# A change to a kernel

A Trainium2 kernel in raw Bass. Each change is traced through the code before it is run; then its result is given, and at the end why.

## The inputs

From the reference program:

~~~python
kernel_name = 'mk_flamingo_gated_d1_seqx_r8_330a80'
~~~

The reference program's inputs, by name, type and shape:

~~~text
x: float32 [8, 128, 128]
ctx_1024: float32 [8, 128, 128]
g_xattn: float32 [1]
g_ffn: float32 [1]
L0_xattn_Wq: float32 [128, 128]
L0_xattn_Wk: float32 [128, 128]
L0_xattn_Wv: float32 [128, 128]
L0_xattn_Wo: float32 [128, 128]
L0_ffn_ln_gamma: float32 [128]
L0_ffn_ln_beta: float32 [128]
L0_ffn_router_w: float32 [8, 128]
L0_ffn_gate_up_w: float32 [8, 768, 128]
L0_ffn_down_w: float32 [8, 128, 384]
L0_ffn_shared_gate_up_w: float32 [256, 128]
L0_ffn_shared_down_w: float32 [128, 128]
~~~

## The kernel

This version passes the check below. Parts that the changes do not touch are left out, as marked.

~~~python
import concourse.bass as bass
from concourse import mybir
from contextlib import ExitStack
B, T, D = 8, 128, 128
H, HD = 16, 8
SETS, ROWS = 4, 4
COPIES = 3
E, F = 8, 384
FC = F // T
SF = 128
PAIRS = 2 * B * T
TILES = PAIRS // T + E - 1
TT = TILES + 1
HALF = B * T // 2
UNITS = SETS * B
EPS = 1e-5
GU, DN = 2 * F, FC * D
CREDIT = 16
SKIP = 4096.0
WQ, WK, WV, WO, WSG, WSU, WSD, WR = 0, 128, 256, 384, 512, 640, 768, 896
WSMALL = WR + E
C_ID, C_LT, C_CM, C_SL, C_TL = 0, 128, 256, 384, 512
C_LQ, C_LK, C_EW, C_J, C_PK, C_TK, C_ON = 536, 537, 538, 546, 554, 570, 586
CONST = 588
def gated_layer(nc, x_h, ctxT_h, vec_h, wsmall_h, wgu_h, wdn_h, const_h, out_h):
    f32, f32r, bf16, i32 = mybir.dt.float32, mybir.dt.float32r, mybir.dt.bfloat16, mybir.dt.int32
    ALU, ACT, AX = mybir.AluOpType, mybir.ActivationFunctionType, mybir.AxisListType.X
    ctx = ExitStack()
    with ctx:
        def sb(name, shape, dt=f32):
            return ctx.enter_context(nc.sbuf_tensor(name, shape, dt))
        def sem(name):
            return ctx.enter_context(nc.semaphore(name))
        norm_d = nc.dram_tensor("norm_d", (B * T, D), f32, kind="Internal").ap()
        y_d = nc.dram_tensor("y_d", (PAIRS, D), f32, kind="Internal").ap()
        X = sb("X", [T, B * D])
        cT = sb("cT", [D, 2, T])
        vec = sb("vec", [T, 2 * D + 2])
        wsm = sb("wsm", [D, WSMALL])
        wstk = sb("wstk", [D, 2, SETS, 4 * 32])
        cst = sb("cst", [T, CONST])
        identb = sb("identb", [T, T], bf16)
        ltb = sb("ltb", [T, T], bf16)
        maskb = sb("maskb", [T, SETS, T], bf16)
        onesb = sb("onesb", [T, T], bf16)
        onesr = sb("onesr", [T, T], f32r)
        slotb = sb("slotb", [T, T], bf16)
        tg = sb("tg", [T, 2])
        st1 = sb("st1", [T, B, 6])
# ... lines 50 to 53 left out
        xn = sb("xn", [T, 2, D])
        xT = sb("xT", [D, T])
        tq = sb("tq", [T, SETS, T], f32r)
        tk = sb("tk", [T, SETS, T], f32r)
        qS = sb("qS", [T, 2, SETS, T], f32r)
        kS = sb("kS", [T, 2, SETS, ROWS, T], f32r)
        V = sb("V", [T, 2, H, HD + 1])
        nm = sb("nm", [T, 4, SETS])
        R = sb("R", [T, 2, SETS, T], f32r)
        P = sb("P", [T, 4, SETS, T])
        rec = sb("rec", [T, H])
        att = sb("att", [T, D])
        aT = sb("aT", [D, T])
        X2 = sb("X2", [T, B * D])
        x2 = sb("x2", [T, 2, D])
        st2 = sb("st2", [T, 2, 6])
        mv2 = sb("mv2", [T, 2, 2])
        ve2 = sb("ve2", [T, 2])
        r2 = sb("r2", [T, 2])
        ng = sb("ng", [T, D])
        nr = sb("nr", [T, 2, D])
        NT = sb("NT", [D, B * T])
        wst = sb("wst", [D, 2, GU])
        WH = sb("WH", [D, E * GU], f32r)
        WL = sb("WL", [D, E * GU], f32r)
        WD = sb("WD", [D, E * DN])
# ... lines 80 to 85 left out
        M = sb("M", [T, 2, B, E])
# ... lines 87 to 92 left out
        base = sb("base", [T, E])
# ... lines 94 to 117 left out
        XG = sb("XG", [T, 4, D])
# ... lines 119 to 123 left out
        Y = sb("Y", [T, 2, D])
        YG = sb("YG", [T, B, 2, D])
        out_sb = sb("out_sb", [T, B, D])
        bank = [ctx.enter_context(nc.psum_tensor(f"bank{n}", [128, 512], f32)) for n in range(8)]
        Sb, Tb, Ob, Qb, Kb, Mi = bank[0:2], bank[2:4], bank[4], bank[5], bank[6], bank[7]
        def sems(name, n):
            return [sem(f"{name}{m}") for m in range(n)]
        ld_small, ld_const, ld_vec, ld_d = (sem("ld_" + n) for n in ("small", "const", "vec", "d"))
        ld_x, ld_c, ld_w, st_n, ld_y = (sems(n, 2) for n in ("ld_x", "ld_c", "ld_w", "st_n", "ld_y"))
        pe_S, pe_T, pe_PV, v_max, p_R, p_mask, a_exp = (
            sems(n, SETS) for n in ("pe_S", "pe_T", "pe_PV", "v_max", "p_R", "p_mask", "a_exp"))
        pe_xT, pe_q, pe_k, pe_v, pe_aT, pe_wo, pe_nT = (sem("pe_" + n) for n in ("xT", "q", "k", "v", "aT", "wo", "nT"))
        v_xn, v_q, v_k, v_rec, v_att, v_x2, v_st2, v_mv2, v_ve2, v_ng, v_n, v_wl = (
            sem("v_" + n) for n in ("xn", "q", "k", "rec", "att", "x2", "st2", "mv2", "ve2", "ng", "n", "wl"))
        a_xT, a_tq, a_tk, a_v, a_aT, a_nT, a_x2, a_wh = (
            sem("a_" + n) for n in ("xT", "tq", "tk", "v", "aT", "nT", "x2", "wh"))
        p_r2 = sem("p_r2")
        v_setup, v_st1, v_ve1, p_set, p_r1, a_tg = (sem(n) for n in ("v_setup", "v_st1", "v_ve1", "p_set", "p_r1", "a_tg"))
        pe_lg, pe_rank, pe_tab, v_rt, a_ex, a_e2, v_ready = (
            sem(n) for n in ("pe_lg", "pe_rank", "pe_tab", "v_rt", "a_ex", "a_e2", "v_ready"))
        pe_sgu, pe_sy, a_ss, v_sh, v_x3 = (sem(n) for n in ("pe_sgu", "pe_sy", "a_ss", "v_sh", "v_x3"))
# ... lines 145 to 147 left out
        p_go, v_go = sem("p_go"), sem("v_go")
        v_f1, v_out, st_o = sem("v_f1"), sem("v_out"), sem("st_o")
        block = ctx.enter_context(nc.Block())
        def done(eng, list_, n, m, by=1):
            q, m = divmod(m, 4)
            if not isinstance(n, int) or n + q >= 0:
                eng.wait_ge(list_[m], (n + (q + 1)) * by)
        def unit_done(eng, list_, i, w):
            q, m = divmod(w, SETS)
            if not isinstance(i, int) or i + q >= 0:
                eng.wait_ge(list_[m], i + (q + 1))
        def seq_done(eng, s, i, c):
            if not isinstance(i, int) or i + c >= 0:
                eng.wait_ge(s, i + (c + 1))
        def load_done(eng, list_, i, c):
            q, m = divmod(c, 2)
            eng.wait_ge(list_[m], i * 8 + 16 * (q + 1))
        def has(i, c):
            return not isinstance(i, int) or 0 <= i + c < B
        def seq(b):
            return bass.ds(b * T, T)
        def over_pairs(eng, body):
            body(0)
            with eng.Fori(2, B - 3, 2) as i:
                body(i)
            body(B - 2)
        def over_tiles(eng, step):
            last = (TILES - 3) // 4
            for m in range(4):
                step(0, m)
            with eng.Fori(1, last) as n:
                for m in range(4):
                    step(n, m)
            for k in range(4 * last, TILES + 2):
                step(k // 4, k % 4)
        def tile_in(n, m):
            return not isinstance(n, int) or 0 <= 4 * n + m < TILES
        @block.sync
        def _(sp):
            def load_x(h):
                bs = slice(h * B // 2, (h + 1) * B // 2)
                sp.dma_start(X[:, :].rearrange("p (b d) -> p b d", b=B)[:, bs, :],
                             x_h.rearrange("(b p) d -> p b d", b=B)[:, bs, :]).then_inc(ld_x[h], 16)
            def load_c(b, c):
                sp.dma_start(cT[:, c, :], ctxT_h[:, seq(b)]).then_inc(ld_c[c], 16)
            def load_w(e, c):
                sp.dma_start(wst[:, c, :], wgu_h[bass.ds(e * D, D), :]).then_inc(ld_w[c], 16)
# ... lines 195 to 197 left out
            load_x(1)
            sp.dma_start(wsm[:, :], wsmall_h).then_inc(ld_small, 16)
            sp.dma_start(cst[:, :], const_h).then_inc(ld_const, 16)
            load_c(0, 0)
            load_c(1, 1)
            sp.dma_start(vec[:, :], vec_h.to_broadcast((T, 2 * D + 2))).then_inc(ld_vec, 16)
            load_w(0, 0)
            load_w(1, 1)
            sp.dma_start(WD[:, :], wdn_h).then_inc(ld_d, 16)
            def pair(i):
                for c in range(2):
                    b = i + c
                    if has(i, c + 2):
                        seq_done(sp, pe_v, i, c)
                        load_c(b + 2, c)
                    if has(i, c - 2):
                        seq_done(sp, v_n, i, c - 2)
                        sp.dma_start(norm_d[seq(b - 2), :], nr[:, c, :]).then_inc(st_n[c], 16)
                    if has(i, c + 2):
                        seq_done(sp, a_wh, i, c)
                        seq_done(sp, v_wl, i, c)
                        load_w(b + 2, c)
            over_pairs(sp, pair)
            for c in range(2):
                seq_done(sp, v_n, B - 2, c)
                sp.dma_start(norm_d[seq(B - 2 + c), :], nr[:, c, :]).then_inc(st_n[c], 16)
            for m in range(4):
                sp.wait_ge(sca[m], 16 * len(range(m, TILES, 4)))
            yv = y_d.rearrange("(b p k) d -> p b (k d)", b=B, k=2)
            for h in range(2):
                bs = slice(h * B // 2, (h + 1) * B // 2)
                sp.dma_start(YG[:, bs, :, :].rearrange("p b k d -> p b (k d)"), yv[:, bs, :]).then_inc(ld_y[h], 16)
            for h in range(2):
                bs = slice(h * B // 2, (h + 1) * B // 2)
                sp.wait_ge(v_out, (h + 1) * B // 2)
                sp.dma_start(out_h.rearrange("(b p) d -> p b d", b=B)[:, bs, :], out_sb[:, bs, :]).then_inc(st_o, 16)
            sp.wait_ge(st_o, 32)
        @block.gpsimd
        def _(pool):
            pool.memset(mhalf[:, :], -0.5).then_inc(p_set, 1)
            for c in range(2):
                pool.memset(kS[:, c].bitcast(f32), 0.0).then_inc(p_set, 1)
            pool.memset(V[:, :, :, HD:HD + 1], 1.0).then_inc(p_set, 1)
            pool.memset(Mb[:, B, :], 0.0).then_inc(p_set, 1)
            pool.wait_ge(p_set, 1)
            pool.wait_ge(v_ve1, 1)
            pool.tensor_tensor(r1[:, :], ve1[:, :], mhalf[:, :], ALU.pow).then_inc(p_r1, 1)
            def diag(i, w):
                unit_done(pool, v_max, i, w)
                unit_done(pool, pe_T, i, w - 2)
                pool.sem_inc(p_go, 1)
                pool.affine_select(out=R[:, w % 2], in_=nm[:, w % 4, :].unsqueeze(2).to_broadcast((T, ROWS, T)),
                                   pattern=[[0, ROWS], [-1, T]], compare_op=ALU.is_equal, fill=0.0, base=0,
                                   channel_multiplier=1).then_inc(p_R[w % 4], 1)
            def causal(i, w):
                unit_done(pool, a_exp, i, w)
                pool.sem_inc(p_go, 1)
                pool.affine_select(out=P[:, w % 4], in_=P[:, w % 4], pattern=[[0, ROWS], [1, T]],
                                   compare_op=ALU.is_ge, fill=0.0, base=0, channel_multiplier=-1).then_inc(p_mask[w % 4], 1)
            def rstd2(i, c):
                seq_done(pool, v_ve2, i, c)
                pool.tensor_tensor(r2[:, c % 2:c % 2 + 1], ve2[:, c % 2:c % 2 + 1], mhalf[:, 0:1], ALU.pow).then_inc(p_r2, 1)
            diag(0, 0)
            def pair(i):
                for w in range(8):
                    c, s = divmod(w, SETS)
                    if has(i, (w + 1) // SETS):
                        diag(i, w + 1)
                    if not isinstance(i, int) or 4 * i + w >= 1:
                        causal(i, w - 1)
                    if s == 0 and has(i, c - 2):
                        rstd2(i, c - 2)
            over_pairs(pool, pair)
            causal(B - 2, 7)
            rstd2(B - 2, 0)
            rstd2(B - 2, 1)
            pool.wait_ge(v_ready, 1)
            for c in range(2):
                pool.wait_ge(st_n[c], CREDIT + 16 * B // 2)
            def gather(n, m):
                done(pool, v_gi, n, m)
                done(pool, pe_gT, n, m - 4)
                pool.sem_inc(p_go, 1)
                pool.indirect_dma_start(XG[:, m % 4, :], None, norm_d, bass.IndirectOffsetOnAxis(gring[:, m % 4:m % 4 + 1], 0),
                                        bounds_check=B * T - 1, oob_is_err=False).then_inc(gat[m % 4], 16)
            def scatter(n, m):
                done(pool, v_si, n, m)
                done(pool, a_y, n, m)
                pool.sem_inc(p_go, 1)
                pool.indirect_dma_start(y_d, bass.IndirectOffsetOnAxis(sring[:, m % 2:m % 2 + 1], 0), Y[:, m % 2, :], None,
                                        bounds_check=PAIRS - 1, oob_is_err=False).then_inc(sca[m % 4], 16)
            for m in range(3):
                gather(0, m)
            def step(n, m):
                if tile_in(n, m + 3):
                    gather(n, m + 3)
                if tile_in(n, m - 2):
                    scatter(n, m - 2)
            over_tiles(pool, step)
        @block.scalar
        def _(act):
# ... lines 299 to 301 left out
            def x_out(i, c):
                seq_done(act, pe_xT, i, c)
                seq_done(act, pe_q, i, c - 1)
                act.activation(xT[:, :], Mi[:, 0:T], ACT.Copy).then_inc(a_xT, 1)
            def qkv(i, c):
                seq_done(act, pe_q, i, c)
                seq_done(act, v_q, i, c - 1)
                act.activation(tq[:, :, :], Qb[:, :].rearrange("p (s t) -> p s t", s=SETS), ACT.Copy,
                               scale=cst[:, C_LQ:C_LQ + 1]).then_inc(a_tq, 1)
                seq_done(act, pe_k, i, c)
                seq_done(act, v_k, i, c - 1)
                act.activation(tk[:, :, :], Kb[:, :].rearrange("p (s t) -> p s t", s=SETS), ACT.Copy,
                               scale=cst[:, C_LK:C_LK + 1]).then_inc(a_tk, 1)
                seq_done(act, pe_v, i, c)
                unit_done(act, pe_PV, i, SETS * (c - 1) - 1)
                act.activation(V[:, c % 2, :, 0:HD], Mi[:, 0:D].rearrange("p (h e) -> p h e", h=H), ACT.Copy)\
                   .then_inc(a_v, 1)
            def expo(i, w):
                unit_done(act, pe_T, i, w)
                unit_done(act, pe_PV, i, w - 4)
                act.activation(P[:, w % 4], Tb[w % 2][:, :].rearrange("p (j t) -> p j t", j=ROWS), ACT.Exp,
                               scale=HD ** -0.5).then_inc(a_exp[w % 4], 1)
            def att_out(i, c):
                seq_done(act, pe_aT, i, c)
                seq_done(act, pe_wo, i, c - 1)
                act.activation(aT[:, :], Mi[:, 0:T], ACT.Copy).then_inc(a_aT, 1)
            def keep(i, c):
                seq_done(act, v_x2, i, c)
                act.activation(X2[:, seq(i + c)], x2[:, c % 2, :], ACT.Copy).then_inc(a_x2, 1)
            def n_out(i, c):
                seq_done(act, pe_nT, i, c)
                act.activation(NT[:, seq(i + c)], Qb[:, 0:T], ACT.Copy).then_inc(a_nT, 1)
            def w_hi(i, c):
                load_done(act, ld_w, i, c)
                act.activation(WH[:, bass.ds((i + c) * GU, GU)], wst[:, c, :], ACT.Copy).then_inc(a_wh, 1)
            x_out(0, 0)
            qkv(0, 0)
            def pair(i):
                for w in range(8):
                    c, s = divmod(w, SETS)
                    if s == 0 and has(i, c + 1):
                        x_out(i, c + 1)
                    if s == 1 and has(i, c + 1):
                        qkv(i, c + 1)
                    if s == 2 and has(i, c - 2):
                        keep(i, c - 2)
                    if s == 3 and has(i, c - 1):
                        att_out(i, c - 1)
                    if s == 3 and has(i, c - 2):
                        n_out(i, c - 2)
                    expo(i, w)
                    if s == 2:
                        w_hi(i, c)
            over_pairs(act, pair)
            last = B - 2
            att_out(last, 1)
            keep(last, 0)
            n_out(last, 0)
            keep(last, 1)
            n_out(last, 1)
            act.wait_ge(v_rt, 2)
            act.activation(ex[:, :, :], lg[:, :, :], ACT.Exp).then_inc(a_ex, 1)
            act.wait_ge(v_rt, V_DP)
            act.activation(col["e2"][:, :], col["dp"][:, :], ACT.Exp).then_inc(a_e2, 1)
            for h in range(2):
                act.wait_ge(pe_sgu, 2 * h + 1)
                act.activation(sS[:, h * HALF:(h + 1) * HALF], bank[3 + h][:, :], ACT.Silu).then_inc(a_ss, 1)
            def tok_hi(n, m):
                done(act, pe_gT, n, m)
                done(act, pe_gu, n, m - 2)
                act.activation(gTh[:, m % 2, :], bank[4][:, 0:T], ACT.Copy).then_inc(a_gh[m % 4], 1)
            tok_hi(0, 0)
            def step(n, m):
                if tile_in(n, m - 1):
                    done(act, pe_hT, n, m - 1)
                    done(act, pe_y, n, m - 3)
                    act.activation(hT[:, (m - 1) % 2, :], bank[5 + (m - 1) % 2][:, 0:F], ACT.Copy).then_inc(a_hT[(m - 1) % 4], 1)
                if tile_in(n, m + 1):
                    tok_hi(n, m + 1)
                if tile_in(n, m - 2):
                    done(act, pe_y, n, m - 2)
                    done(act, sca, n, m - 4, 16)
                    act.activation(Y[:, m % 2, :], bank[7][:, 0:D], ACT.Copy).then_inc(a_y[(m - 2) % 4], 1)
                if tile_in(n, m):
                    done(act, pe_gu, n, m)
                    done(act, v_h, n, m - 2)
                    act.activation(gS[:, m % 2, :], bank[m % 2][:, 0:F], ACT.Silu).then_inc(a_s[m % 4], 1)
            over_tiles(act, step)
        @block.vector
        def _(dve):
# ... lines 392 to 398 left out
            dve.wait_ge(v_st1, 2 * B)
            dve.tensor_scalar(ve1[:, :], mv1[:, :, 1], EPS, None, ALU.add).then_inc(v_ve1, 1)
            for n in range(2):
                dve.memset(wstk[:, n], 0.0).then_inc(v_setup, 1)
            dve.wait_ge(ld_small, 16)
            dve.wait_ge(v_setup, 2)
            for n, o in ((0, WQ), (1, WK)):
                for r in range(COPIES):
                    d = wstk[:, n].rearrange("p s (j r e) -> p (s j) r e", j=ROWS, e=HD)
                    dve.tensor_copy(d[:, :, r, :], wsm[:, o:o + D].rearrange("p (h e) -> p h e", e=HD)).then_inc(v_setup, 1)
            dve.wait_ge(ld_const, 16)
            for dst, src in ((identb[:, :], C_ID), (ltb[:, :], C_LT), (slotb[:, :], C_SL)):
                dve.tensor_copy(dst, cst[:, src:src + T]).then_inc(v_setup, 1)
            dve.tensor_copy(maskb[:, :, :], cst[:, C_CM:C_CM + T].unsqueeze(1).to_broadcast((T, SETS, T))).then_inc(v_setup, 1)
            dve.tensor_copy(onesr[:, :], cst[:, C_ON:C_ON + 1].to_broadcast((T, T))).then_inc(v_setup, 1)
            dve.tensor_copy(onesb[:, :], cst[:, C_ON:C_ON + 1].to_broadcast((T, T))).then_inc(v_setup, 1)
            def normalise(i, c):
                seq_done(dve, pe_xT, i, c - 2)
                b = i + c
                dve.tensor_scalar(xn[:, c % 2, :], X[:, seq(b)], mv1[:, bass.ds(b, 1), 0], r1[:, bass.ds(b, 1)],
                                  ALU.subtract, ALU.mult).then_inc(v_xn, 1)
            def stack(i, c):
                seq_done(dve, a_tq, i, c)
                unit_done(dve, pe_T, i, SETS * (c - 1) - 1)
                dve.tensor_tensor(qS[:, c % 2], Qb[:, :].rearrange("p (s t) -> p s t", s=SETS), tq[:, :, :].bitcast(f32),
                                  ALU.subtract).then_inc(v_q, 1)
                seq_done(dve, a_tk, i, c)
                for j in range(ROWS):
                    r = slice(32 * j, 32 * j + 32)
                    last = dve.tensor_tensor(kS[r, c % 2, :, j, :], Kb[r, :].rearrange("p (s t) -> p s t", s=SETS),
                                             tk[r, :, :].bitcast(f32), ALU.subtract)
                last.then_inc(v_k, 1)
            def negmax(i, w):
                unit_done(dve, pe_S, i, w)
                unit_done(dve, p_R, i, w - 4)
                dve.tensor_reduce(nm[:, w % 4, :], Sb[w % 2][:, :].rearrange("p (j t) -> p j t", j=ROWS), AX, ALU.max,
                                  negate=True).then_inc(v_max[w % 4], 1)
            def weigh(i, c):
                o = Ob[:, 0:H * (HD + 1)].rearrange("p (h e) -> p h e", h=H)
                unit_done(dve, pe_PV, i, SETS * c + SETS - 1)
                dve.reciprocal(rec[:, :], o[:, :, HD]).then_inc(v_rec, 1)
                seq_done(dve, v_rec, i, c)
                seq_done(dve, pe_aT, i, c - 1)
                dve.tensor_tensor(att[:, :].rearrange("p (h e) -> p h e", h=H), o[:, :, 0:HD],
                                  rec[:, :].unsqueeze(2).to_broadcast((T, H, HD)), ALU.mult).then_inc(v_att, 1)
            def residual(i, c):
                b = i + c
                seq_done(dve, pe_wo, i, c)
                dve.scalar_tensor_tensor(x2[:, c % 2, :], Mi[:, 0:D], tg[:, 0:1], X[:, seq(b)], ALU.mult,
                                         ALU.add).then_inc(v_x2, 1)
                seq_done(dve, v_x2, i, c)
                dve.bn_stats(st2[:, c % 2, :], x2[:, c % 2, :]).then_inc(v_st2, 1)
                seq_done(dve, v_st2, i, c)
                dve.sem_inc(v_go, 1)
                dve.bn_aggr(mv2[:, c % 2, :], st2[:, c % 2, :]).then_inc(v_mv2, 1)
                seq_done(dve, v_mv2, i, c)
                dve.tensor_scalar(ve2[:, c % 2:c % 2 + 1], mv2[:, c % 2, 1:2], 1.0 + EPS, EPS * EPS, ALU.mult,
                                  ALU.add).then_inc(v_ve2, 1)
            def normed(i, c):
                q, m = divmod(c, 2)
                dve.wait_ge(st_n[m], i * 8 + 16 * (q + 1))
                dve.scalar_tensor_tensor(ng[:, :], x2[:, c % 2, :], mv2[:, c % 2, 0:1], vec[:, 0:D], ALU.subtract,
                                         ALU.mult).then_inc(v_ng, 1)
                seq_done(dve, v_ng, i, c)
                seq_done(dve, p_r2, i, c)
                dve.scalar_tensor_tensor(nr[:, c % 2, :], ng[:, :], r2[:, c % 2:c % 2 + 1], vec[:, D:2 * D], ALU.mult,
                                         ALU.add).then_inc(v_n, 1)
            def w_lo(i, c):
                e = bass.ds((i + c) * GU, GU)
                seq_done(dve, a_wh, i, c)
                dve.tensor_tensor(WL[:, e], wst[:, c, :], WH[:, e].bitcast(f32), ALU.subtract).then_inc(v_wl, 1)
            dve.wait_ge(p_r1, 1)
            normalise(0, 0)
            normalise(0, 1)
# ... lines 473 to 476 left out
            def pair(i):
                for w in range(8):
                    c, s = divmod(w, SETS)
                    if has(i, (w + 1) // SETS):
                        negmax(i, w + 1)
                    if s == 0 and has(i, c - 2):
                        residual(i, c - 2)
                    if s == 1 and has(i, c + 1):
                        stack(i, c + 1)
                    if s == 1 and has(i, c - 2):
                        normed(i, c - 2)
                    if s == 2 and has(i, c - 1):
                        weigh(i, c - 1)
                    if s == 2 and has(i, c + 2):
                        normalise(i, c + 2)
                    if s == 3:
                        w_lo(i, c)
            over_pairs(dve, pair)
            last = B - 2
            residual(last, 0)
# ... lines 497 to 501 left out
            def link(ins):
                steps[0] += 1
                ins.then_inc(v_rt, 1)
                dve.wait_ge(v_rt, steps[0])
            def wide(a):
                return a.unsqueeze(2).to_broadcast((T, B, E))
# ... lines 508 to 571 left out
            for h in range(2):
                hs = slice(h * HALF, (h + 1) * HALF)
                dve.wait_ge(a_ss, h + 1)
                dve.wait_ge(pe_sgu, 2 * h + 2)
                dve.tensor_tensor(sH[:, hs], sS[:, hs], bank[5 + h][:, :], ALU.mult).then_inc(v_sh, 1)
            for h in range(2):
                hs = slice(h * HALF, (h + 1) * HALF)
                dve.wait_ge(pe_sy, h + 1)
                dve.scalar_tensor_tensor(X2[:, hs], bank[h][:, :], tg[:, 1:2], X2[:, hs], ALU.mult, ALU.add).then_inc(v_x3, 1)
            def tok_lo(n, m):
                done(dve, a_gh, n, m)
                done(dve, pe_gu, n, m - 2)
                dve.tensor_tensor(gTl[:, m % 2, :], bank[4][:, 0:T], gTh[:, m % 2, :].bitcast(f32),
                                  ALU.subtract).then_inc(v_gl[m % 4], 1)
            def in_indices(n, m):
                done(dve, gat, n, m - 4, 16)
                dve.tensor_copy(gring[:, m % 4:m % 4 + 1], gtok[:, bass.ds(4 * n + m, 1)]).then_inc(v_gi[m % 4], 1)
            def out_indices(n, m):
                done(dve, sca, n, m - 2, 16)
                dve.tensor_copy(sring[:, m % 2:m % 2 + 1], sidx[:, bass.ds(4 * n + m, 1)]).then_inc(v_si[m % 4], 1)
# ... lines 592 to 594 left out
            def step(n, m):
                if tile_in(n, m + 3):
                    in_indices(n, m + 3)
                if tile_in(n, m - 2):
                    out_indices(n, m - 2)
                if tile_in(n, m + 1):
                    tok_lo(n, m + 1)
                if tile_in(n, m):
                    done(dve, a_s, n, m)
                    done(dve, pe_hT, n, m - 2)
                    dve.tensor_tensor(gH[:, m % 2, :], gS[:, m % 2, :], bank[2 + m % 2][:, 0:F], ALU.mult).then_inc(v_h[m % 4], 1)
# ... lines 606 to 621 left out
        def _(pe):
            ident = cst[:, C_ID:C_ID + T]
            def x_T(i, c):
                seq_done(pe, v_xn, i, c)
                seq_done(pe, a_v, i, c - 1)
                seq_done(pe, v_x2, i, c - 3)
                pe.transpose(Mi[:, 0:T], xn[:, c % 2, :], ident).then_inc(pe_xT, 1)
            def qkv(i, c):
                seq_done(pe, a_xT, i, c)
                for s in range(SETS):
                    last = pe.matmul(Qb[:, s * T:(s + 1) * T], wstk[:, 0, s, :], xT[:, :], start=True, stop=True)
                last.then_inc(pe_q, 1)
                load_done(pe, ld_c, i, c)
                seq_done(pe, v_k, i, c - 1)
                for s in range(SETS):
                    last = pe.matmul(Kb[:, s * T:(s + 1) * T], wstk[:, 1, s, :], cT[:, c % 2, :], start=True, stop=True)
                last.then_inc(pe_k, 1)
                pe.matmul(Mi[:, 0:D], cT[:, c % 2, :], wsm[:, WV:WV + D], start=True, stop=True).then_inc(pe_v, 1)
            def scores(i, w):
                c, s = divmod(w, SETS)
                if s == 0:
                    seq_done(pe, v_q, i, c)
                    seq_done(pe, v_k, i, c)
                unit_done(pe, v_max, i, w - 2)
                pe.matmul(Sb[w % 2][:, :], identb[:, :], maskb[:, :, :].rearrange("p s t -> p (s t)"), start=True, stop=False)
                pe.matmul(Sb[w % 2][:, :], qS[:, c % 2, s, :], kS[:, c % 2, s].rearrange("p j t -> p (j t)"), start=False,
                          stop=True).then_inc(pe_S[w % 4], 1)
            def scores_T(i, w):
                c, s = divmod(w, SETS)
                unit_done(pe, a_exp, i, w - 2)
                for j in range(ROWS):
                    pe.matmul(Tb[w % 2][:, j * T:(j + 1) * T], kS[:, c % 2, s, j, :], qS[:, c % 2, s, :], start=(j == 0), stop=False)
                unit_done(pe, p_R, i, w)
                pe.matmul(Tb[w % 2][:, :], onesr[:, :], R[:, w % 2].rearrange("p j t -> p (j t)"), start=False,
                          stop=True).then_inc(pe_T[w % 4], 1)
            def values(i, w):
                c, s = divmod(w, SETS)
                unit_done(pe, p_mask, i, w)
                if s == 0:
                    seq_done(pe, a_v, i, c)
                    seq_done(pe, v_att, i, c - 1)
                for j in range(ROWS):
                    h = ROWS * s + j
                    last = pe.matmul(Ob[:, h * (HD + 1):(h + 1) * (HD + 1)], P[:, w % 4, j, :], V[:, c % 2, h, :],
                                     start=(s == 0 and j == 0), stop=(s == SETS - 1 and j == ROWS - 1))
                last.then_inc(pe_PV[w % 4], 1)
            def att_T(i, c):
                seq_done(pe, v_att, i, c)
                pe.transpose(Mi[:, 0:T], att[:, :], ident).then_inc(pe_aT, 1)
            def out_proj(i, c):
                seq_done(pe, a_aT, i, c)
                pe.matmul(Mi[:, 0:D], aT[:, :], wsm[:, WO:WO + D], start=True, stop=True).then_inc(pe_wo, 1)
            def n_T(i, c):
                seq_done(pe, v_n, i, c)
                pe.transpose(Qb[:, 0:T], nr[:, c % 2, :], ident).then_inc(pe_nT, 1)
            pe.wait_ge(v_setup, 2 + 2 * COPIES + 6)
            x_T(0, 0)
            qkv(0, 0)
            pe.wait_ge(p_set, 4)
            scores(0, 0)
            def pair(i):
                for w in range(8):
                    c, s = divmod(w, SETS)
                    if has(i, (w + 1) // SETS):
                        scores(i, w + 1)
                    if not isinstance(i, int) or 4 * i + w >= 2:
                        values(i, w - 2)
                    if s == 0 and has(i, c + 1):
                        x_T(i, c + 1)
                    if s == 1 and has(i, c + 1):
                        qkv(i, c + 1)
                    if s == 3 and has(i, c - 2):
                        seq_done(pe, v_q, i, c + 1 if has(i, c + 1) else c)
                        n_T(i, c - 2)
                    scores_T(i, w)
                    if s == 2 and has(i, c - 1):
                        seq_done(pe, a_v, i, c + 1 if has(i, c + 1) else c)
                        att_T(i, c - 1)
                    if s == 3 and has(i, c - 1):
                        out_proj(i, c - 1)
            over_pairs(pe, pair)
            last = B - 2
            values(last, 6)
            values(last, 7)
            seq_done(pe, v_x2, last, 0)
            att_T(last, 1)
# ... lines 708 to 711 left out
            for b in range(B):
                pe.wait_ge(a_nT, b + 1)
                mm = pe.matmul(bank[0][:, b * E:(b + 1) * E], NT[:, b * T:(b + 1) * T], wsm[:, WR:WR + E], start=(b == 0),
                               stop=(b == B - 1))
# ... lines 716 to 737 left out
            def tok_T(n, m):
                done(pe, gat, n, m, 16)
                done(pe, v_gl, n, m - 1)
                pe.transpose(bank[4][:, 0:T], XG[:, m % 4, :], ident).then_inc(pe_gT[m % 4], 1)
            pe.wait_ge(v_x3, 2)
            pe.wait_ge(ld_d, 16)
            for c in range(2):
                pe.wait_ge(v_wl, E // 2)
            tok_T(0, 0)
            def step(n, m):
                k = 4 * n + m
                if tile_in(n, m):
                    e = pe.value_load(goff[0:1, bass.ds(k, 1)], min_val=0, max_val=(E - 1) * GU)
                    done(pe, a_gh, n, m)
                    done(pe, v_gl, n, m)
                    done(pe, a_s, n, m - 2)
                    done(pe, v_h, n, m - 2)
                    gh, gl = gTh[:, m % 2, :], gTl[:, m % 2, :]
                    for o, bk in ((0, bank[m % 2]), (F, bank[2 + m % 2])):
                        w = bass.ds(e + o, F)
                        pe.matmul(bk[:, 0:F], gh, WH[:, w], start=True, stop=False)
                        pe.matmul(bk[:, 0:F], gl, WH[:, w], start=False, stop=False)
                        last = pe.matmul(bk[:, 0:F], gh, WL[:, w], start=False, stop=True)
                    last.then_inc(pe_gu[m % 4], 1)
                if tile_in(n, m - 1):
                    done(pe, v_h, n, m - 1)
                    done(pe, a_hT, n, m - 3)
                    for f in range(FC):
                        last = pe.transpose(bank[5 + (m - 1) % 2][:, f * T:(f + 1) * T], gH[:, (m - 1) % 2, f * T:(f + 1) * T], ident)
                    last.then_inc(pe_hT[(m - 1) % 4], 1)
                if tile_in(n, m + 1):
                    tok_T(n, m + 1)
                if tile_in(n, m - 2):
                    e = pe.value_load(doff[0:1, bass.ds(k - 2, 1)], min_val=0, max_val=(E - 1) * DN)
                    done(pe, a_hT, n, m - 2)
                    done(pe, a_y, n, m - 3)
                    for f in range(FC):
                        last = pe.matmul(bank[7][:, 0:D], hT[:, m % 2, f * T:(f + 1) * T], WD[:, bass.ds(e + f * D, D)],
                                         start=(f == 0), stop=(f == FC - 1))
                    last.then_inc(pe_y[(m - 2) % 4], 1)
            over_tiles(pe, step)
V_MB = 5 + 5 + 6 + 1
V_DP = V_MB + 1
V_BV = V_DP + 6 + 3 + 4 + 2 + 2
def kernel(**inputs):
# ... lines 783 to 800 left out
    const[:, C_TK:C_TK + 2 * B] = 2 * T * _np.tile(_np.arange(B), 2)
# ... lines 802 to 817 left out
    for name, v in arrays.items():
        ins["in_" + name] = _np.ascontiguousarray(v)
        args.append(nc.dram_tensor("in_" + name, v.shape, _mybir.dt.from_np(v.dtype), kind="ExternalInput").ap())
    args.append(nc.dram_tensor("out", (B * T, D), _mybir.dt.float32, kind="ExternalOutput").ap())
# ... lines 822 to 825 left out
~~~

## The check

Each version is built for the chip and then run in the instruction-level simulator with its race detector on. The run must end, and the outputs must be finite and agree with the reference within bounds. A version can fail by a data race, a semaphore race, a deadlock, NaN or inf, wrong values, a read of memory that it has not written, or a refusal by the build. The simulator fills memory that was never written with NaN and refuses most reads of bytes that still belong to an earlier tile.

## Change 1, to the kernel above

~~~diff
--- before.py
+++ after.py
@@ -43,7 +43,6 @@
         ltb = sb("ltb", [T, T], bf16)
         maskb = sb("maskb", [T, SETS, T], bf16)
         onesb = sb("onesb", [T, T], bf16)
-        onesr = sb("onesr", [T, T], f32r)
         slotb = sb("slotb", [T, T], bf16)
         tg = sb("tg", [T, 2])
         st1 = sb("st1", [T, B, 6])
@@ -57,10 +56,11 @@
         tk = sb("tk", [T, SETS, T], f32r)
         qS = sb("qS", [T, 2, SETS, T], f32r)
         kS = sb("kS", [T, 2, SETS, ROWS, T], f32r)
+        kC = sb("kC", [T, SETS, T], f32r)
         V = sb("V", [T, 2, H, HD + 1])
         nm = sb("nm", [T, 4, SETS])
-        R = sb("R", [T, 2, SETS, T], f32r)
-        P = sb("P", [T, 4, SETS, T])
+        P = sb("P", [T, 2, ROWS, T])
+        PT = sb("PT", [T, 2, ROWS, T])
         rec = sb("rec", [T, H])
         att = sb("att", [T, D])
         aT = sb("aT", [D, T])
@@ -129,15 +129,14 @@
         def sems(name, n):
             return [sem(f"{name}{m}") for m in range(n)]
         ld_small, ld_const, ld_vec, ld_d = (sem("ld_" + n) for n in ("small", "const", "vec", "d"))
-        ld_x, ld_c, ld_w, st_n, ld_y = (sems(n, 2) for n in ("ld_x", "ld_c", "ld_w", "st_n", "ld_y"))
-        pe_S, pe_T, pe_PV, v_max, p_R, p_mask, a_exp = (
-            sems(n, SETS) for n in ("pe_S", "pe_T", "pe_PV", "v_max", "p_R", "p_mask", "a_exp"))
+        ld_x, ld_c, ld_w, st_k, st_n, ld_y = (sems(n, 2) for n in ("ld_x", "ld_c", "ld_w", "st_k", "st_n", "ld_y"))
+        pe_S, pe_T, pe_PV, v_max, a_exp, a_PT = (sems(n, SETS) for n in ("pe_S", "pe_T", "pe_PV", "v_max", "a_exp", "a_PT"))
         pe_xT, pe_q, pe_k, pe_v, pe_aT, pe_wo, pe_nT = (sem("pe_" + n) for n in ("xT", "q", "k", "v", "aT", "wo", "nT"))
-        v_xn, v_q, v_k, v_rec, v_att, v_x2, v_st2, v_mv2, v_ve2, v_ng, v_n, v_wl = (
-            sem("v_" + n) for n in ("xn", "q", "k", "rec", "att", "x2", "st2", "mv2", "ve2", "ng", "n", "wl"))
-        a_xT, a_tq, a_tk, a_v, a_aT, a_nT, a_x2, a_wh = (
-            sem("a_" + n) for n in ("xT", "tq", "tk", "v", "aT", "nT", "x2", "wh"))
-        p_r2 = sem("p_r2")
+        v_xn, v_q, v_kc, v_k, v_rec, v_att, v_x2, v_st2, v_mv2, v_ve2, v_ng, v_n = (
+            sem("v_" + n) for n in ("xn", "q", "kc", "k", "rec", "att", "x2", "st2", "mv2", "ve2", "ng", "n"))
+        a_xT, a_tq, a_tk, a_v, a_aT, a_nT, a_wh = (
+            sem("a_" + n) for n in ("xT", "tq", "tk", "v", "aT", "nT", "wh"))
+        p_r2, p_x2, p_wl = (sem("p_" + n) for n in ("r2", "x2", "wl"))
         v_setup, v_st1, v_ve1, p_set, p_r1, a_tg = (sem(n) for n in ("v_setup", "v_st1", "v_ve1", "p_set", "p_r1", "a_tg"))
         pe_lg, pe_rank, pe_tab, v_rt, a_ex, a_e2, v_ready = (
             sem(n) for n in ("pe_lg", "pe_rank", "pe_tab", "v_rt", "a_ex", "a_e2", "v_ready"))
@@ -159,9 +158,9 @@
         def seq_done(eng, s, i, c):
             if not isinstance(i, int) or i + c >= 0:
                 eng.wait_ge(s, i + (c + 1))
-        def load_done(eng, list_, i, c):
+        def load_done(eng, list_, i, c, by=1):
             q, m = divmod(c, 2)
-            eng.wait_ge(list_[m], i * 8 + 16 * (q + 1))
+            eng.wait_ge(list_[m], i * (8 * by) + 16 * by * (q + 1))
         def has(i, c):
             return not isinstance(i, int) or 0 <= i + c < B
         def seq(b):
@@ -204,9 +203,18 @@
             load_w(0, 0)
             load_w(1, 1)
             sp.dma_start(WD[:, :], wdn_h).then_inc(ld_d, 16)
+            def stack(i, c):
+                seq_done(sp, v_kc, i, c)
+                unit_done(sp, pe_S, i, SETS * (c - 1) - 1)
+                for j in (2, 3):
+                    r = slice(32 * j, 32 * j + 32)
+                    sp.dma_start(kS[r, c % 2, :, j, :].bitcast(f32), kC[r, :, :].bitcast(f32)).then_inc(st_k[c % 2], 16)
+            stack(0, 0)
             def pair(i):
                 for c in range(2):
                     b = i + c
+                    if has(i, c + 1):
+                        stack(i, c + 1)
                     if has(i, c + 2):
                         seq_done(sp, pe_v, i, c)
                         load_c(b + 2, c)
@@ -215,7 +223,7 @@
                         sp.dma_start(norm_d[seq(b - 2), :], nr[:, c, :]).then_inc(st_n[c], 16)
                     if has(i, c + 2):
                         seq_done(sp, a_wh, i, c)
-                        seq_done(sp, v_wl, i, c)
+                        seq_done(sp, p_wl, i, c)
                         load_w(b + 2, c)
             over_pairs(sp, pair)
             for c in range(2):
@@ -242,35 +250,29 @@
             pool.wait_ge(p_set, 1)
             pool.wait_ge(v_ve1, 1)
             pool.tensor_tensor(r1[:, :], ve1[:, :], mhalf[:, :], ALU.pow).then_inc(p_r1, 1)
-            def diag(i, w):
-                unit_done(pool, v_max, i, w)
-                unit_done(pool, pe_T, i, w - 2)
-                pool.sem_inc(p_go, 1)
-                pool.affine_select(out=R[:, w % 2], in_=nm[:, w % 4, :].unsqueeze(2).to_broadcast((T, ROWS, T)),
-                                   pattern=[[0, ROWS], [-1, T]], compare_op=ALU.is_equal, fill=0.0, base=0,
-                                   channel_multiplier=1).then_inc(p_R[w % 4], 1)
-            def causal(i, w):
-                unit_done(pool, a_exp, i, w)
-                pool.sem_inc(p_go, 1)
-                pool.affine_select(out=P[:, w % 4], in_=P[:, w % 4], pattern=[[0, ROWS], [1, T]],
-                                   compare_op=ALU.is_ge, fill=0.0, base=0, channel_multiplier=-1).then_inc(p_mask[w % 4], 1)
             def rstd2(i, c):
                 seq_done(pool, v_ve2, i, c)
                 pool.tensor_tensor(r2[:, c % 2:c % 2 + 1], ve2[:, c % 2:c % 2 + 1], mhalf[:, 0:1], ALU.pow).then_inc(p_r2, 1)
-            diag(0, 0)
+            def keep(i, c):
+                seq_done(pool, v_x2, i, c)
+                pool.sem_inc(p_go, 1)
+                pool.tensor_copy(X2[:, seq(i + c)], x2[:, c % 2, :]).then_inc(p_x2, 1)
+            def w_lo(i, c):
+                e = bass.ds((i + c) * GU, GU)
+                seq_done(pool, a_wh, i, c)
+                pool.sem_inc(p_go, 1)
+                pool.tensor_tensor(WL[:, e], wst[:, c, :], WH[:, e].bitcast(f32), ALU.subtract).then_inc(p_wl, 1)
             def pair(i):
-                for w in range(8):
-                    c, s = divmod(w, SETS)
-                    if has(i, (w + 1) // SETS):
-                        diag(i, w + 1)
-                    if not isinstance(i, int) or 4 * i + w >= 1:
-                        causal(i, w - 1)
-                    if s == 0 and has(i, c - 2):
+                for c in range(2):
+                    if has(i, c - 2):
                         rstd2(i, c - 2)
+                    if has(i, c - 2):
+                        keep(i, c - 2)
+                    w_lo(i, c)
             over_pairs(pool, pair)
-            causal(B - 2, 7)
-            rstd2(B - 2, 0)
-            rstd2(B - 2, 1)
+            for c in range(2):
+                rstd2(B - 2, c)
+                keep(B - 2, c)
             pool.wait_ge(v_ready, 1)
             for c in range(2):
                 pool.wait_ge(st_n[c], CREDIT + 16 * B // 2)
@@ -309,7 +311,7 @@
                 act.activation(tq[:, :, :], Qb[:, :].rearrange("p (s t) -> p s t", s=SETS), ACT.Copy,
                                scale=cst[:, C_LQ:C_LQ + 1]).then_inc(a_tq, 1)
                 seq_done(act, pe_k, i, c)
-                seq_done(act, v_k, i, c - 1)
+                seq_done(act, v_kc, i, c - 1)
                 act.activation(tk[:, :, :], Kb[:, :].rearrange("p (s t) -> p s t", s=SETS), ACT.Copy,
                                scale=cst[:, C_LK:C_LK + 1]).then_inc(a_tk, 1)
                 seq_done(act, pe_v, i, c)
@@ -317,17 +319,21 @@
                 act.activation(V[:, c % 2, :, 0:HD], Mi[:, 0:D].rearrange("p (h e) -> p h e", h=H), ACT.Copy)\
                    .then_inc(a_v, 1)
             def expo(i, w):
+                unit_done(act, v_max, i, w)
+                unit_done(act, pe_T, i, w - 2)
+                for j in range(ROWS):
+                    last = act.activation(P[:, w % 2, j, :], Sb[w % 2][:, j * T:(j + 1) * T], ACT.Exp,
+                                          bias=nm[:, w % 4, j:j + 1])
+                last.then_inc(a_exp[w % 4], 1)
+            def p_out(i, w):
                 unit_done(act, pe_T, i, w)
-                unit_done(act, pe_PV, i, w - 4)
-                act.activation(P[:, w % 4], Tb[w % 2][:, :].rearrange("p (j t) -> p j t", j=ROWS), ACT.Exp,
-                               scale=HD ** -0.5).then_inc(a_exp[w % 4], 1)
+                unit_done(act, pe_PV, i, w - 2)
+                act.activation(PT[:, w % 2], Tb[w % 2][:, :].rearrange("p (j t) -> p j t", j=ROWS), ACT.Copy)\
+                   .then_inc(a_PT[w % 4], 1)
             def att_out(i, c):
                 seq_done(act, pe_aT, i, c)
                 seq_done(act, pe_wo, i, c - 1)
                 act.activation(aT[:, :], Mi[:, 0:T], ACT.Copy).then_inc(a_aT, 1)
-            def keep(i, c):
-                seq_done(act, v_x2, i, c)
-                act.activation(X2[:, seq(i + c)], x2[:, c % 2, :], ACT.Copy).then_inc(a_x2, 1)
             def n_out(i, c):
                 seq_done(act, pe_nT, i, c)
                 act.activation(NT[:, seq(i + c)], Qb[:, 0:T], ACT.Copy).then_inc(a_nT, 1)
@@ -339,25 +345,24 @@
             def pair(i):
                 for w in range(8):
                     c, s = divmod(w, SETS)
+                    expo(i, w)
                     if s == 0 and has(i, c + 1):
                         x_out(i, c + 1)
+                    if not isinstance(i, int) or 4 * i + w >= 1:
+                        p_out(i, w - 1)
                     if s == 1 and has(i, c + 1):
                         qkv(i, c + 1)
-                    if s == 2 and has(i, c - 2):
-                        keep(i, c - 2)
+                    if s == 2:
+                        w_hi(i, c)
                     if s == 3 and has(i, c - 1):
                         att_out(i, c - 1)
                     if s == 3 and has(i, c - 2):
                         n_out(i, c - 2)
-                    expo(i, w)
-                    if s == 2:
-                        w_hi(i, c)
             over_pairs(act, pair)
             last = B - 2
+            p_out(last, 7)
             att_out(last, 1)
-            keep(last, 0)
             n_out(last, 0)
-            keep(last, 1)
             n_out(last, 1)
             act.wait_ge(v_rt, 2)
             act.activation(ex[:, :, :], lg[:, :, :], ACT.Exp).then_inc(a_ex, 1)
@@ -405,12 +410,12 @@
             for n, o in ((0, WQ), (1, WK)):
                 for r in range(COPIES):
                     d = wstk[:, n].rearrange("p s (j r e) -> p (s j) r e", j=ROWS, e=HD)
-                    dve.tensor_copy(d[:, :, r, :], wsm[:, o:o + D].rearrange("p (h e) -> p h e", e=HD)).then_inc(v_setup, 1)
+                    dve.tensor_scalar(d[:, :, r, :], wsm[:, o:o + D].rearrange("p (h e) -> p h e", e=HD),
+                                      HD ** -0.5 if n == 0 else 1.0, None, ALU.mult).then_inc(v_setup, 1)
             dve.wait_ge(ld_const, 16)
             for dst, src in ((identb[:, :], C_ID), (ltb[:, :], C_LT), (slotb[:, :], C_SL)):
                 dve.tensor_copy(dst, cst[:, src:src + T]).then_inc(v_setup, 1)
             dve.tensor_copy(maskb[:, :, :], cst[:, C_CM:C_CM + T].unsqueeze(1).to_broadcast((T, SETS, T))).then_inc(v_setup, 1)
-            dve.tensor_copy(onesr[:, :], cst[:, C_ON:C_ON + 1].to_broadcast((T, T))).then_inc(v_setup, 1)
             dve.tensor_copy(onesb[:, :], cst[:, C_ON:C_ON + 1].to_broadcast((T, T))).then_inc(v_setup, 1)
             def normalise(i, c):
                 seq_done(dve, pe_xT, i, c - 2)
@@ -419,18 +424,22 @@
                                   ALU.subtract, ALU.mult).then_inc(v_xn, 1)
             def stack(i, c):
                 seq_done(dve, a_tq, i, c)
-                unit_done(dve, pe_T, i, SETS * (c - 1) - 1)
+                unit_done(dve, pe_S, i, SETS * (c - 1) - 1)
                 dve.tensor_tensor(qS[:, c % 2], Qb[:, :].rearrange("p (s t) -> p s t", s=SETS), tq[:, :, :].bitcast(f32),
                                   ALU.subtract).then_inc(v_q, 1)
                 seq_done(dve, a_tk, i, c)
-                for j in range(ROWS):
+                if has(i, c - 1):
+                    load_done(dve, st_k, i, c - 1, 2)
+                dve.tensor_tensor(kC[:, :, :], Kb[:, :].rearrange("p (s t) -> p s t", s=SETS), tk[:, :, :].bitcast(f32),
+                                  ALU.subtract).then_inc(v_kc, 1)
+                seq_done(dve, v_kc, i, c)
+                for j in (0, 1):
                     r = slice(32 * j, 32 * j + 32)
-                    last = dve.tensor_tensor(kS[r, c % 2, :, j, :], Kb[r, :].rearrange("p (s t) -> p s t", s=SETS),
-                                             tk[r, :, :].bitcast(f32), ALU.subtract)
+                    last = dve.tensor_copy(kS[r, c % 2, :, j, :], kC[r, :, :])
                 last.then_inc(v_k, 1)
             def negmax(i, w):
                 unit_done(dve, pe_S, i, w)
-                unit_done(dve, p_R, i, w - 4)
+                unit_done(dve, a_exp, i, w - 4)
                 dve.tensor_reduce(nm[:, w % 4, :], Sb[w % 2][:, :].rearrange("p (j t) -> p j t", j=ROWS), AX, ALU.max,
                                   negate=True).then_inc(v_max[w % 4], 1)
             def weigh(i, c):
@@ -463,10 +472,6 @@
                 seq_done(dve, p_r2, i, c)
                 dve.scalar_tensor_tensor(nr[:, c % 2, :], ng[:, :], r2[:, c % 2:c % 2 + 1], vec[:, D:2 * D], ALU.mult,
                                          ALU.add).then_inc(v_n, 1)
-            def w_lo(i, c):
-                e = bass.ds((i + c) * GU, GU)
-                seq_done(dve, a_wh, i, c)
-                dve.tensor_tensor(WL[:, e], wst[:, c, :], WH[:, e].bitcast(f32), ALU.subtract).then_inc(v_wl, 1)
             dve.wait_ge(p_r1, 1)
             normalise(0, 0)
             normalise(0, 1)
@@ -489,8 +494,6 @@
                         weigh(i, c - 1)
                     if s == 2 and has(i, c + 2):
                         normalise(i, c + 2)
-                    if s == 3:
-                        w_lo(i, c)
             over_pairs(dve, pair)
             last = B - 2
             residual(last, 0)
@@ -632,7 +635,7 @@
                     last = pe.matmul(Qb[:, s * T:(s + 1) * T], wstk[:, 0, s, :], xT[:, :], start=True, stop=True)
                 last.then_inc(pe_q, 1)
                 load_done(pe, ld_c, i, c)
-                seq_done(pe, v_k, i, c - 1)
+                seq_done(pe, v_kc, i, c - 1)
                 for s in range(SETS):
                     last = pe.matmul(Kb[:, s * T:(s + 1) * T], wstk[:, 1, s, :], cT[:, c % 2, :], start=True, stop=True)
                 last.then_inc(pe_k, 1)
@@ -642,27 +645,26 @@
                 if s == 0:
                     seq_done(pe, v_q, i, c)
                     seq_done(pe, v_k, i, c)
-                unit_done(pe, v_max, i, w - 2)
+                    load_done(pe, st_k, i, c, 2)
+                unit_done(pe, a_exp, i, w - 2)
                 pe.matmul(Sb[w % 2][:, :], identb[:, :], maskb[:, :, :].rearrange("p s t -> p (s t)"), start=True, stop=False)
                 pe.matmul(Sb[w % 2][:, :], qS[:, c % 2, s, :], kS[:, c % 2, s].rearrange("p j t -> p (j t)"), start=False,
                           stop=True).then_inc(pe_S[w % 4], 1)
-            def scores_T(i, w):
-                c, s = divmod(w, SETS)
-                unit_done(pe, a_exp, i, w - 2)
+            def weights_T(i, w):
+                unit_done(pe, a_exp, i, w)
+                unit_done(pe, a_PT, i, w - 2)
                 for j in range(ROWS):
-                    pe.matmul(Tb[w % 2][:, j * T:(j + 1) * T], kS[:, c % 2, s, j, :], qS[:, c % 2, s, :], start=(j == 0), stop=False)
-                unit_done(pe, p_R, i, w)
-                pe.matmul(Tb[w % 2][:, :], onesr[:, :], R[:, w % 2].rearrange("p j t -> p (j t)"), start=False,
-                          stop=True).then_inc(pe_T[w % 4], 1)
+                    last = pe.transpose(Tb[w % 2][:, j * T:(j + 1) * T], P[:, w % 2, j, :], ident)
+                last.then_inc(pe_T[w % 4], 1)
             def values(i, w):
                 c, s = divmod(w, SETS)
-                unit_done(pe, p_mask, i, w)
+                unit_done(pe, a_PT, i, w)
                 if s == 0:
                     seq_done(pe, a_v, i, c)
                     seq_done(pe, v_att, i, c - 1)
                 for j in range(ROWS):
                     h = ROWS * s + j
-                    last = pe.matmul(Ob[:, h * (HD + 1):(h + 1) * (HD + 1)], P[:, w % 4, j, :], V[:, c % 2, h, :],
+                    last = pe.matmul(Ob[:, h * (HD + 1):(h + 1) * (HD + 1)], PT[:, w % 2, j, :], V[:, c % 2, h, :],
                                      start=(s == 0 and j == 0), stop=(s == SETS - 1 and j == ROWS - 1))
                 last.then_inc(pe_PV[w % 4], 1)
             def att_T(i, c):
@@ -674,7 +676,7 @@
             def n_T(i, c):
                 seq_done(pe, v_n, i, c)
                 pe.transpose(Qb[:, 0:T], nr[:, c % 2, :], ident).then_inc(pe_nT, 1)
-            pe.wait_ge(v_setup, 2 + 2 * COPIES + 6)
+            pe.wait_ge(v_setup, 2 + 2 * COPIES + 5)
             x_T(0, 0)
             qkv(0, 0)
             pe.wait_ge(p_set, 4)
@@ -682,25 +684,27 @@
             def pair(i):
                 for w in range(8):
                     c, s = divmod(w, SETS)
+                    if not isinstance(i, int) or 4 * i + w >= 1:
+                        weights_T(i, w - 1)
                     if has(i, (w + 1) // SETS):
                         scores(i, w + 1)
+                    if s == 0 and has(i, c + 1):
+                        x_T(i, c + 1)
                     if not isinstance(i, int) or 4 * i + w >= 2:
                         values(i, w - 2)
-                    if s == 0 and has(i, c + 1):
-                        x_T(i, c + 1)
                     if s == 1 and has(i, c + 1):
                         qkv(i, c + 1)
-                    if s == 3 and has(i, c - 2):
-                        seq_done(pe, v_q, i, c + 1 if has(i, c + 1) else c)
-                        n_T(i, c - 2)
-                    scores_T(i, w)
                     if s == 2 and has(i, c - 1):
                         seq_done(pe, a_v, i, c + 1 if has(i, c + 1) else c)
                         att_T(i, c - 1)
                     if s == 3 and has(i, c - 1):
                         out_proj(i, c - 1)
+                    if s == 3 and has(i, c - 2):
+                        seq_done(pe, v_q, i, c + 1 if has(i, c + 1) else c)
+                        n_T(i, c - 2)
             over_pairs(pe, pair)
             last = B - 2
+            weights_T(last, 7)
             values(last, 6)
             values(last, 7)
             seq_done(pe, v_x2, last, 0)
@@ -741,8 +745,7 @@
                 pe.transpose(bank[4][:, 0:T], XG[:, m % 4, :], ident).then_inc(pe_gT[m % 4], 1)
             pe.wait_ge(v_x3, 2)
             pe.wait_ge(ld_d, 16)
-            for c in range(2):
-                pe.wait_ge(v_wl, E // 2)
+            pe.wait_ge(p_wl, E)
             tok_T(0, 0)
             def step(n, m):
                 k = 4 * n + m
~~~

### Trace

1. The diff hunk by hunk:
 - `onesr`, `R` and the four-slot `P` go. `kC`, a two-slot `P` and a two-slot `PT` come.
 - Semaphores: `p_R`, `p_mask`, `v_wl`, `a_x2` go. `st_k`, `a_PT`, `v_kc`, `p_x2`, `p_wl` come.
 - `load_done` gains `by`.
 - SP: gains `stack`, two DMAs per batch from `kC` into `kS` (j = 2, 3), and waits `p_wl` in place of `v_wl`.
 - Pool: loses `diag` and `causal`; gains `keep` (X2) and `w_lo` (WL).
 - ACT: `expo` now reads `Sb` with bias `nm`; `p_out` copies `Tb` to `PT`; `keep` goes.
 - DVE: scales the Q copies of `wstk`, drops `onesr`, writes `kC`, copies j = 0, 1; `negmax` waits `a_exp`; `w_lo` goes.
 - PE: `weights_T` transposes `P`; `values` reads `PT`; waits and order change; `v_setup` target becomes 2+6+5; `p_wl` is waited to `E`.

2. Space and constants. Per partition, `R` frees 4096 B, `onesr` 512 B, `P` shrinks 8192 to 4096 B; `PT` adds 4096 B and `kC` 2048 B, so SBUF use falls by 2560 B. `v_setup`: 2 memsets, 6 Q/K copies, then 3 + `maskb` + `onesb` = 5, total 13, matching the wait.

3. `st_k` counts. Each batch adds 32 to `st_k[b%2]`. `load_done(..., 2)` waits `i*16 + 32*(q+1)`: batch 0 gives 32; batch 2 (i=2, c=0) gives 64; batch 1 seen as i=2, c=-1 gives 32+0 = 32. Can batch b+2 add to the semaphore while a wait for b is pending? SP's `stack` waits `pe_S` of the last unit of b, after PE's own `st_k` wait, and its `v_kc` wait follows DVE's. Every wait also asks for the full total. The counts agree.

4. `kC` and `kS`. DVE rewrites `kC` only after `load_done(dve, st_k, i, c - 1, 2)`, so both DMA reads have ended; its own copies wait `v_kc`. The DMA bitcasts both sides to f32, so there is no cast on a hardware queue. `kS[c%2]` is overwritten after `pe_S` of unit `SETS*(c-1)-1`, the last matmul reading that slot, since `scores_T` is gone. PE waits both `v_k` and `st_k` before `scores`. The order against Pool's first memset of `kS` runs through DVE: `dve.wait_ge(p_r1, 1)` precedes `v_kc`, though DVE lines 473 to 476 are not printed.

5. Attention PSUM. `scores(w)` overwrites `Sb[w%2]` after `a_exp(w-2)`, which itself follows `v_max(w-2)`, so neither reader is open. `expo(w)` waits `v_max(w)` before ACT reads the bank DVE has read. `expo(w)` overwrites `P[w%2]` after `pe_T(w-2)`; `weights_T(w)` overwrites `Tb[w%2]` after `a_PT(w-2)`; `p_out(w)` overwrites `PT[w%2]` after `pe_PV(w-2)`; `nm` is reused after `a_exp(w-4)`. The rotations are closed.

6. Values. Q is scaled by `HD ** -0.5` at `wstk`, so `Sb` holds scaled scores plus mask, and `bias=nm` with scale 1 gives exp(s - max) with masked entries at zero, if the mask constant is large, which is not printed. The transpose yields key-major `PT`, the orientation `values` needs.

7. Does any engine pair lock up? PE step w: `weights_T(w-1)` needs `expo(w-1)`, done in ACT step w-1; `scores(w+1)` needs the same. ACT step w: `expo(w)` needs scores from PE step w-1; `p_out(w-1)` needs `weights_T(w-1)`, first in PE step w. At w=5, `values(3)` precedes `qkv(2)`, so `a_v`'s wait for `pe_PV` of unit 3 can end. SP at b=2: `stack(3)`, `load_c(4)`, store of batch 0, `load_w(4)` all need only batch-2 work, before `stack(4)`, needed late in batch 3. No cycle appears.

8. `wst` and `WL`. SP reloads `wst[c]` after `a_wh` and `p_wl`, so both readers are done. The final PE wait `pe.wait_ge(p_wl, E)` asks for 8, Pool's total. This move has its wait.

9. `keep` moved from ACT to Pool: who orders its read of `x2`? `residual(b)` overwrites the slot `keep(b-2)` reads. Pool's order is `rstd2(b-2)`, `keep(b-2)`, `w_lo(b)`, `rstd2(b-1)`; DVE's `normed(b-1)` waits `p_r2(b-1)` and comes before `residual(b)` in the loop. Each Q7 core handles its share in order, so that covers it. For `residual(7)` against `keep(5)` the answer depends on whether `normed(6)` comes first, in unprinted lines 497 to 501.

10. Who orders `keep`'s write of `X2` before its reader? The reader is DVE's `dve.scalar_tensor_tensor(X2[:, hs], bank[h][:, :], tg[:, 1:2], X2[:, hs], ...)`. `p_x2` is incremented in `keep` and no printed line waits on it; unchanged lines cannot name it, since it is new. So only a transitive path remains. Batches 0 to 6 have one: `keep(6)` precedes `rstd2(7)`, and `normed(7)` must wait `p_r2` at 8. Batch 7 ends Pool's tail: `rstd2(B - 2, 1)` then `keep(B - 2, 1)`. `p_r2` reaches 8 before `keep(7)` even starts.

11. Does anything later on Pool release DVE? After `keep(7)` Pool waits `v_ready` and `st_n`, then gathers; its next signals are `gat`. PE's first printed `gat` wait is in `tok_T(0, 0)`, after `pe.wait_ge(v_x3, 2)`, so after the `X2` update itself. DVE's `gat` waits are in `in_indices`, first effective in tile steps. `p_wl` reaches 8 in `w_lo(7)`, before `keep(7)`, and PE waits it after `v_x3` as well. `p_go` is raised before the copy and so proves nothing about it.

12. Before the change the path existed without any wait on `a_x2`: ACT ran `keep(last, 1)`, then `n_out(last, 1)` raising `a_nT`, which PE waits on (`pe.wait_ge(a_nT, b + 1)`) for the router, and `a_ss` later on ACT was waited on by DVE. Moving the copy to Pool cut that path. The Trainium skill's overview says engines run in parallel and synchronize only by semaphores, so Pool's write of `X2[:, 7*T:8*T]` and DVE's read and rewrite of the second half (h = 1) are unordered. In time the copy probably lands long before, so the values would likely be right; the race detector is what catches it.

13. Weighing: rotations, `st_k` counts and deadlock close. The unordered `X2` write of the last batch stands whatever the schedule, and the possible `x2` conflict at `residual(7)` is of the same class. The unprinted DVE and PE middle sections could hide an ordering only through an older Pool semaphore raised after `keep(7)`. A data race on `X2` is expected to be reported.

Verdict before the run: it fails with a data race (chance of passing: 15 in 100).

### Result

The version failed with a data race.

~~~text
RaceCondition: Single-core race (core 0)
READ(X2) without proper synchronization with prior op WRITE(X2) which is Pool instruction #35, but this READ is only synchronized with Pool instructions through #34.
Prior Instruction I-274 :  PL TensorCopy out=[dt.float32@X2_set+896:[[1024, 128], [1, 128]]] in=[dt.float32@x2_set+128:[[256, 128], [1, 128]]]  update:S[p_x2]++1
Current Instruction I-1402 : DVE TensorScalarPtr wait:S[pe_sy]>=2 out=[dt.float32@X2_set+512:[[1024, 128], [1, 512]]] in=[dt.float32@bank1_set:[[512, 128], [1, 512]], dt.float32@tg_set+1:[[2, 128], [1, 1]], dt.float32@X2_set+512:[[1024, 128], [1, 512]]] op0=AluOpType.mult reverse0=False op1=AluOpType.add reverse1=False apply_transpose=False is_tensor_scalar_addr=False is_scalar_tensor_tensor=True is_tensor_tensor_scan=False negate_second_output=False  update:S[v_x3]++1
~~~

## Trying a fix

Steps 10 and 11 found this fault. The prior write is `keep` of batch 7, Pool #35, at X2 offset 896 with `p_x2`. DVE I-1402 is the h = 1 update from offset 512, ordered only through #34. It needs a wait on `p_x2`, which reaches B.

~~~diff
--- before.py
+++ after.py
@@ -580,4 +580,5 @@
             for h in range(2):
                 hs = slice(h * HALF, (h + 1) * HALF)
+                dve.wait_ge(p_x2, B)
                 dve.wait_ge(pe_sy, h + 1)
                 dve.scalar_tensor_tensor(X2[:, hs], bank[h][:, :], tg[:, 1:2], X2[:, hs], ALU.mult, ALU.add).then_inc(v_x3, 1)
~~~

Pool runs `keep` six times inside `over_pairs` and twice in its tail, so `p_x2` ends at 8 and the wait is met only by the full total. Those copies need only `v_x2`, raised much earlier on DVE, so no cycle arises. The `x2` slot at `residual(7)` likely holds, since this report came from a later instruction. Wrong values, should the unprinted mask constant be small, are the main remaining risk. Chance of passing: 88 in 100.

The patched version passed the check.

The run confirms that a wait for all eight copies closes the race; the version was not run on a chip. The patch cures the fault. At h = 0 only batches 0 to 3 are read, so waiting for B also holds h = 0 behind batch 7's copy, which it does not read (copies 0 to 6 were already ordered through `p_r2`); the repeat at h = 1 adds nothing. "Those copies need only `v_x2`" is false: in order, Pool also waits `v_ve2` and `a_wh`. The forecast's `x2` slot guessed at left-out lines.

## Why change 1 failed

The deciding rule is the one step 12 takes from the Trainium skill's overview: engines run in parallel and synchronise only through semaphores. Before the change, ACT made the copy, and its later signals, `a_nT` and `a_ss`, stood behind it.

On a chip nothing in the failing version holds the read back either, so stale or overwritten columns are possible, though the long gap makes it unlikely in time (not run).

The trace in hindsight. Steps 10 to 12 decided it. Step 10 goes too far in saying that `p_r2` reaches 8 before `keep(7)` even starts: `keep` does not wait on `p_r2`, so one Q7 core may begin its share of the copy while another is still in `rstd2(7)`. What decides is that the signal is not raised behind the copy. Step 11 names too few semaphores, which leaves the verdict as it is: `gather` and `scatter` also run `pool.sem_inc(p_go, 1)` after `keep(7)`, so `gat` and `sca` are not the only Pool semaphores raised after it. No printed line waits on `p_go`, and the message shows that no path reached the reader. Step 9 left the `x2` slot at `residual(7)` against `keep(5)` open on left-out lines; the message does not name it, the repair adds nothing there, and the patched version passed, so the checker found it ordered. Step 4 leaned on DVE lines not printed for `kS`, step 6 on an unprinted mask constant; the patched version, with the same lines, settles both for the simulator. Step 7's finding of no cycle is borne out by that pass too.

To carry over. When a write moves to another engine, list which later signals of the old engine ordered it for its reader, and check that every iteration's write on the new engine, the last one included, has an increment that the reader waits on, directly or through other engines: its own, or one on a later compute instruction or drain of that engine. A new semaphore that nobody waits on is a hint, not proof: nobody waited on `a_x2` either, and the copy on ACT was ordered by later signals.
